# A change to a kernel

A Trainium2 kernel in raw Bass. Each change is traced through the code before it is run; then its result is given, and at the end why.

## The inputs

From the reference program:

~~~python
kernel_name = 'mk_conv_preact_d1_conv_nchw256_r4_664ca6'
_drawn_inputs = setup_inputs
def setup_inputs(seed: int=0):
    np.random.seed(seed)
    _w = jnp.asarray
    def _rec_inputs():
        import jax
        import jax.numpy as jnp
        _gk = jax.random.key(seed)
        x = -0.0003929 + 0.9999 * jax.random.normal(jax.random.fold_in(_gk, 1), (16, 64, 16, 16), jnp.float32)
        return x
    x = _rec_inputs()
    def _L0_conv_setup():
        import jax, jax.numpy as jnp
        import numpy as np
        HEADS = 8
        DIM_HEAD = 16
        DIM = 64
        HIDDEN = HEADS * DIM_HEAD
        EPS = 1e-05
        def group_norm(x, w, b, groups, eps=EPS):
            B, C, H, W = x.shape
            xg = x.reshape(B, groups, C // groups, H, W)
            mu = xg.mean(axis=(2, 3, 4), keepdims=True)
            var = xg.var(axis=(2, 3, 4), keepdims=True)
            xg = (xg - mu) * jax.lax.rsqrt(var + eps)
            x = xg.reshape(B, C, H, W)
            return x * w[None, :, None, None] + b[None, :, None, None]
        key = jax.random.key(seed)
        ks = jax.random.split(key, 4)
        B, H, W = (16, 16, 16)
        x = jax.random.normal(ks[0], (B, DIM, H, W), dtype=jnp.float32)
        qkv_w = jax.random.normal(ks[1], (3 * HIDDEN, DIM), dtype=jnp.float32) * 0.02
        qkv_b = jnp.zeros((3 * HIDDEN,), dtype=jnp.float32)
        out_w = jax.random.normal(ks[2], (DIM, HIDDEN), dtype=jnp.float32) * 0.02
        out_b = jnp.zeros((DIM,), dtype=jnp.float32)
        gn1_w = jnp.ones((DIM,), dtype=jnp.float32)
        gn1_b = jnp.zeros((DIM,), dtype=jnp.float32)
        gn2_w = jnp.ones((DIM,), dtype=jnp.float32)
        gn2_b = jnp.zeros((DIM,), dtype=jnp.float32)
        return {'x': x, 'gn1_w': gn1_w, 'gn1_b': gn1_b, 'qkv_w': qkv_w, 'qkv_b': qkv_b, 'out_w': out_w, 'out_b': out_b, 'gn2_w': gn2_w, 'gn2_b': gn2_b}
    _L0_conv_all = _L0_conv_setup()
    _L0_conv_in = {k: v for k, v in _L0_conv_all.items() if k in ('gn1_w', 'gn1_b', 'qkv_w', 'qkv_b', 'out_w', 'out_b', 'gn2_w', 'gn2_b')}
    del _L0_conv_all
    return {'x': x, 'L0_conv_gn1_w': _L0_conv_in['gn1_w'], 'L0_conv_gn1_b': _L0_conv_in['gn1_b'], 'L0_conv_qkv_w': _L0_conv_in['qkv_w'], 'L0_conv_qkv_b': _L0_conv_in['qkv_b'], 'L0_conv_out_w': _L0_conv_in['out_w'], 'L0_conv_out_b': _L0_conv_in['out_b'], 'L0_conv_gn2_w': _L0_conv_in['gn2_w'], 'L0_conv_gn2_b': _L0_conv_in['gn2_b']}
def setup_inputs(seed=0):
    import zlib
    import numpy as np
    out = dict(_drawn_inputs(seed))
    spreads = {'L0_conv_gn1_w': (1.0, 0.6),
     'L0_conv_gn1_b': (0.0, 0.507),
     'L0_conv_qkv_b': (0.0, 0.1),
     'L0_conv_out_b': (0.0, 0.1),
     'L0_conv_gn2_w': (1.0, 0.2),
     'L0_conv_gn2_b': (0.0, 0.1)}
    factors = {'L0_conv_qkv_w': 3.233}
    for name, (base, spread) in spreads.items():
        noise = np.random.default_rng([zlib.crc32(name.encode()), seed]).standard_normal(out[name].shape)
        drawn = base * np.exp(spread * noise) if base else spread * noise
        out[name] = jnp.asarray(drawn.astype(out[name].dtype))
    for name, factor in factors.items():
        out[name] = (out[name] * factor).astype(out[name].dtype)
    return out
~~~

## The kernel

This version passes the check below. Parts that the changes do not touch are left out, as marked.

~~~python
import numpy as np
import concourse.bass as bass
import concourse.mybir as mybir
from contextlib import ExitStack
F32 = mybir.dt.float32
F32R = mybir.dt.float32r
ALU = mybir.AluOpType
ACT = mybir.ActivationFunctionType
AX = mybir.AxisListType
IMAGES, CHANNELS, SIDE = 16, 64, 16
PIX = SIDE * SIDE
HEADS, DIM = 8, 16
HIDDEN = HEADS * DIM
PAIRS = IMAGES // 2
P = 2 * CHANNELS
CHUNKS = PIX // 128
BLOCKS = 2 * CHUNKS
GROUPS = 32
GROUP_CH = CHANNELS // GROUPS
EPS = 1e-5
QSCALE = DIM ** -0.5
GROUPED = ((0, 1), (1, 4), (4, 8))
LAST = len(GROUPED) - 1
DMA = 16
GN1_W, GN1_B, OUT_B, GN2_W, GN2_B, LOW_ROW, PARAMS = range(7)
TILE = 64
TILES = HIDDEN // TILE
CENTER, AVG_IMAGE, MATRICES = slice(0, P), slice(P, 2 * P), 2 * P + TILE
HEAD_MASK = slice(2 * P, 2 * P + TILE)
Q, KV = slice(0, HIDDEN), slice(HIDDEN, 3 * HIDDEN)
FOLDS = CHANNELS + 1
IMAGE_SIZE = CHANNELS * PIX
EARLY = 2
DIRECT = 4
WARM = (7, 4, 7, 4, 6, 1)
def attention_kernel(nc, x, params, weights, b_qkv, matrices, out):
    ctx = ExitStack()
    with ctx:
        def sb(name, shape, dt=F32):
            return ctx.enter_context(nc.sbuf_tensor(name, shape, dt))
        def sem(name):
            return ctx.enter_context(nc.semaphore(name))
        def bank(name, shape):
            return ctx.enter_context(nc.psum_tensor(name, shape, F32))
        x_sb = sb("x_sb", [P, PAIRS, PIX])
        par_avg = sb("par_avg", [P, PARAMS + P])
        par, avg_group = par_avg[:, 0:PARAMS], par_avg[:, PARAMS:PARAMS + P]
        mats = sb("mats", [P, MATRICES])
        w_all = sb("w_all", [P, 3 * HIDDEN + FOLDS])
        w_f, wo_sb = w_all[:, 0:3 * HIDDEN], w_all[:, 3 * HIDDEN:]
        brow = sb("brow", [P, 3 * HIDDEN])
        bhigh = sb("bhigh", [P, 3 * HIDDEN], F32R)
        bsplit = sb("bsplit", [P, 3 * HIDDEN], F32R)
        ones = sb("ones", [P, 128], F32R)
# ... lines 55 to 57 left out
        dev = sb("dev", [P, PAIRS])
        dev2 = sb("dev2", [P, PAIRS])
        gvar = sb("gvar", [P, PAIRS])
        minus_mean_x = sb("minus_mean_x", [P, PAIRS])
        scaled_mean = sb("scaled_mean", [P, PAIRS])
        pow_in = sb("pow_in", [P, 2, PAIRS])
        rstd = sb("rstd", [P, 2, PAIRS])
        minus_half = sb("minus_half", [P, PAIRS])
        coef_a = sb("coef_a", [P, PAIRS])
        mean_a = sb("mean_a", [P, PAIRS])
        coef_b = sb("coef_b", [P, PAIRS])
# ... lines 69 to 86 left out
        obc = sb("obc", [P, 1])
# ... lines 88 to 97 left out
        kv_ps = [bank(f"kv_ps{u}", [128, 2, CHUNKS, 2, HEADS, DIM]) for u in range(2)]
        q_ps = bank("q_ps", [128, 2, 2, PIX])
        o_ps = [bank(f"o_ps{u}", [128, 512]) for u in range(2)]
        MEAN, VAR = PIX + 2 * TILE, PIX + 2 * TILE + 1
        AVG, OBC = 512 - 2 * PAIRS, 512 - 2 * PAIRS - 1
        gavg_banks = (o_ps[0], o_ps[1], o_ps[1])
        x_in = [sem(f"x_in{n}") for n in range(len(GROUPED))]
        par_in, mats_in, w_in, b_in = (sem(n) for n in ("par_in", "mats_in", "w_in", "b_in"))
        half_ready, b_zero, ones_ready, scales_ready = sem("half_ready"), sem("b_zero"), sem("ones_ready"), sem("scales_ready")
        w_ready, bhigh_ready, b_ready = sem("w_ready"), sem("bhigh_ready"), sem("b_ready")
        wsum_step, wsum_ready = sem("wsum_step"), sem("wsum_ready")
        obc_ready = sem("obc_ready")
        xstat_ready, xmv_ready, gavg_done = sem("xstat_ready"), sem("xmv_ready"), sem("gavg_done")
        dev_ready, dev2_ready, gvar_ready = sem("dev_ready"), sem("dev2_ready"), sem("gvar_ready")
        mean_x_ready, scaled_ready = sem("mean_x_ready"), sem("scaled_ready")
        pow_ready, rstd_ready, mean_a_ready = sem("pow_ready"), sem("rstd_ready"), sem("mean_a_ready")
        pow0_ready, rstd0_ready, mean_r_ready = sem("pow0_ready"), sem("rstd0_ready"), sem("mean_r_ready")
        coef_ready, rest_ready = sem("coef_ready"), sem("rest_ready")
# ... lines 116 to 132 left out
        def folded(image):
            return slice(image * FOLDS, (image + 1) * FOLDS)
        def o_of(p):
            if p == PAIRS - 1:
                return kv_ps[(p - 1) % 2][:, 0, :, :, :, :].rearrange("p c t g d -> p (c t g d)")
            return o_ps[p % 2][:]
# ... lines 139 to 144 left out
        def context_of(p):
            return o_of(p)[:, PIX:PIX + 2 * TILE].rearrange("p (i d) -> p i d", i=2)
        def there(p):
            return 0 <= p < PAIRS
        def wait(eng, semaphore, value):
            if value > 0:
                eng.wait_ge(semaphore, value)
        def group_of(p):
            return next(g for g, (a, b) in enumerate(GROUPED) if p < b)
        def of(tensor, p):
            return tensor[:, p:p + 1]
        block = ctx.enter_context(nc.Block())
        @block.sync
        def _(sp):
            x_pair = x.rearrange("(p b) c n -> p (b c) n", b=2)
            o_pair = out.rearrange("(p b) c n -> p (b c) n", b=2)
            for n, (a, b) in enumerate(GROUPED):
                sp.dma_start(x_sb[:, a:b, :], x_pair[a:b].rearrange("p c n -> c p n")).then_inc(x_in[n], DMA)
                if n == 0:
                    sp.dma_start(w_all[:, 0:3 * HIDDEN + CHANNELS], weights).then_inc(w_in, DMA)
            for p in range(PAIRS):
                sp.wait_ge(res_ready, p + 1)
                sp.dma_start(o_pair[p], res[:, p, :]).then_inc(stored, DMA)
            sp.wait_ge(stored, DMA * PAIRS)
        @block.gpsimd
        def _(pool):
            nc.gpsimd.memset(brow[:], 0.0).then_inc(b_zero, 1)
            nc.gpsimd.memset(minus_half[:], -0.5).then_inc(half_ready, 1)
            nc.gpsimd.memset(scales[:].bitcast(F32), QSCALE).then_inc(scales_ready, 1)
            def group_rstd(g):
                a, b = GROUPED[g]
                pool.wait_ge(pow_ready, g + 1)
                nc.gpsimd.tensor_tensor(rstd[:, 1, a:b], pow_in[:, 1, a:b], minus_half[:, a:b],
                                        ALU.pow).then_inc(rstd_ready, 1)
            def residual_rstd():
                pool.wait_ge(pow0_ready, 1)
                nc.gpsimd.tensor_tensor(rstd[:, 0, :], pow_in[:, 0, :], minus_half[:],
                                        ALU.pow).then_inc(rstd0_ready, 1)
            def key_sums(p):
                if not 0 <= p < PAIRS - 1:
                    return
                r = p % 2
                pool.wait_ge(kexp_ready, p + 1)
                wait(pool, tree_step, 3 * p)
                e = ek[:, r, :].rearrange("p (g d) -> p g d", d=DIM)
                nc.gpsimd.tensor_tensor(tree[:], e[:, :, 0:8], e[:, :, 8:16], ALU.add).then_inc(tree_step, 1)
                pool.wait_ge(tree_step, 3 * p + 1)
                nc.gpsimd.tensor_tensor(tree2[:], tree[:, :, 0:4], tree[:, :, 4:8],
                                        ALU.add).then_inc(tree_step, 1)
                pool.wait_ge(tree_step, 3 * p + 2)
                wait(pool, ksum_ready, p)
                nc.gpsimd.tensor_tensor(tree3[:], tree2[:, :, 0:2], tree2[:, :, 2:4],
                                        ALU.add).then_inc(tree_step, 1)
                pool.wait_ge(tree_step, 3 * p + 3)
                wait(pool, rks_ready, p - 1)
                nc.gpsimd.tensor_tensor(ks[:, r, :], tree3[:, :, 0], tree3[:, :, 1],
                                        ALU.add).then_inc(ksum_ready, 1)
            def gn2_scale(p):
                if not there(p):
                    return
                r = p % 2
                pool.wait_ge(ve_ready, p + 1)
                wait(pool, coef_o_ready, p - 1)
                nc.gpsimd.tensor_tensor(orstd[:, r:r + 1], ve[:, r:r + 1], minus_half[:, 0:1],
                                        ALU.pow).then_inc(gn2_ready, 1)
            def residual(p):
                if not there(p):
                    return
                pool.wait_ge(rest_ready, 1)
                shift = of(rest0, p)
                if p < DIRECT:
                    pool.wait_ge(bias_o_ready, p + 1)
                    shift = of(bias_o, p % 2)
                nc.gpsimd.tensor_scalar(skip[:, p, :], x_sb[:, p, :], of(coef_p, p), shift,
                                        ALU.mult, ALU.add).then_inc(skip_ready, 1)
            pool.wait_ge(half_ready, 1)
            group_rstd(0)
            group_rstd(1)
            key_sums(0)
            key_sums(1)
            key_sums(2)
            group_rstd(2)
            residual_rstd()
            for i in range(3, PAIRS - 1):
                gn2_scale(i - 3)
                residual(i - 3)
                key_sums(i)
            gn2_scale(PAIRS - 4)
            for p in range(PAIRS - 4, PAIRS):
# ... lines 234 to 236 left out
        @block.scalar
        def _(act):
            act.dma_start(par_avg[:], params).then_inc(par_in, DMA)
            act.wait_ge(b_zero, 1)
            act.dma_start(brow[0:97:32, :], b_qkv).then_inc(b_in, DMA)
            act.dma_start(mats[:], matrices).then_inc(mats_in, DMA)
            act.preload_act_table(ACT.Exp)
            def bias_high():
                act.wait_ge(b_in, DMA)
                nc.scalar.activation(bhigh[:], brow[:], ACT.Copy).then_inc(bhigh_ready, 1)
            def affine(p):
                if not EARLY <= p < PAIRS:
                    return
                act.wait_ge(coef_ready, group_of(p) + 1)
                for image in range(2):
                    wait(act, kv_done[image], p - 1)
                    wait(act, q_done[image], p - 1)
                nc.scalar.activation(xn[:, p % 2, :], x_sb[:, p, :], ACT.Identity, bias=of(coef_b, p),
                                     scale=of(coef_a, p)).then_inc(xn_ready[p % 2], 1)
            def key_exp(p):
                if not there(p):
                    return
                r = p % 2
                act.wait_ge(ksub_ready, p + 1)
                nc.scalar.activation(ek[:, r, :], ek[:, r, :], ACT.Exp).then_inc(kexp_ready, 1)
            def query_exp(p):
                if not there(p):
                    return
                r = p % 2
                act.wait_ge(qmax_ready, p + 1)
                wait(act, out_done, p - 2)
                wait(act, rq_ready, p - 2)
                for image in range(2):
                    last = nc.scalar.activation(eq[:, p % 3, image, :], q_ps[:, image, 0, :], ACT.Exp,
                                                bias=nqmax[:, r, image:image + 1],
                                                accum_out=qs[:, p % 3, image:image + 1])
                last.then_inc(qexp_ready, 1)
# ... lines 274 to 284 left out
            def squares(p):
                if not there(p):
                    return
                r = p % 2
                act.wait_ge(out_done, p + 1)
                act.wait_ge(nb_ready, p + 1)
                wait(act, var_done, p - 1)
                nc.scalar.activation(osq[:, r, :], o_of(p)[:, 0:PIX], ACT.Square, bias=of(nb, r),
                                     accum_out=of(ssq, r)).then_inc(ssq_ready, 1)
            def centred(p):
# ... lines 295 to 297 left out
                if p - 2 >= DIRECT:
                    act.wait_ge(res_ready, p - 1)
                nc.scalar.activation(oc[:, r, :], o_of(p)[:, 0:PIX], ACT.Identity,
                                     bias=of(nb, r)).then_inc(oc_ready, 1)
            bias_high()
            key_exp(0)
            query_exp(0)
            for i in range(1, PAIRS - 1):
                affine(i + 1)
                fold_copy(i - 2)
                key_exp(i)
                squares(i - 2)
                centred(i - 2)
                query_exp(i)
            key_exp(PAIRS - 1)
# ... lines 313 to 323 left out
        def _(pe):
            def warm_up(count, to):
                for n in range(count):
                    nc.tensor.matmul(to, ones[:], ones[:].unsqueeze(1).broadcast_to([P, 4, 128]),
                                     start=True, stop=True, skip_group_check=True)
            def group_average(g):
                a, b = GROUPED[g]
                pe.wait_ge(xmv_ready, g + 1)
                if g == 2:
                    pe.wait_ge(pow_ready, 2)
                    pe.wait_ge(obc_ready, 1)
                ins = nc.tensor.matmul(gavg_banks[g][:, AVG:AVG + 2 * (b - a)], avg_group,
                                       xmv[:, a:b, :], start=True, stop=True, skip_group_check=True)
                if g == 1:
                    pe.wait_ge(mats_in, DMA)
                    ins = nc.tensor.matmul(gavg_banks[g][:, OBC:OBC + 1], mats[:, CENTER],
                                           par[:, OUT_B:OUT_B + 1], start=True, stop=True,
                                           skip_group_check=True)
                ins.then_inc(gavg_done, 1)
            def bias(p):
                r = p % 2
                wait(pe, vs_ready, p - 1)
                pe.wait_ge(b_ready, 1)
                for image in range(2):
                    nc.tensor.matmul(kv_ps[r][:, image, :, :, :, :], ones[rows(image), :],
                                     bsplit[rows(image), KV].unsqueeze(1).broadcast_to(
                                         [CHANNELS, CHUNKS, 2 * HIDDEN]),
                                     start=True, stop=False, skip_group_check=True)
            def keys_values(p):
                if not there(p):
                    return
                r = p % 2
                pe.wait_ge(xn_ready[r], p // 2 + 1)
                for chunk in range(CHUNKS):
                    for image in range(2):
# ... lines 359 to 364 left out
            def queries(p):
# ... lines 366 to 370 left out
                pe.wait_ge(w_ready, 1)
                pe.wait_ge(scales_ready, 1)
                for image in range(2):
                    nc.tensor.matmul(q_ps[:, image, 0, :], bsplit[rows(image), Q], scales[rows(image), 0:PIX],
# ... lines 375 to 378 left out
            def context(p):
                if not there(p):
                    return
                r = p % 2
                pe.wait_ge(vs_ready, p + 1)
                if p < PAIRS - 1:
                    if p - 2 < DIRECT:
                        wait(pe, res_ready, p - 1)
                    else:
                        pe.wait_ge(ve_ready, p - 1)
                if p < 2:
                    pe.wait_ge(pow_ready, 2 * p + 1)
                for image in range(2):
                    for chunk in range(CHUNKS):
                        for t in range(TILES):
                            part = slice(t * TILE, (t + 1) * TILE)
# ... lines 395 to 401 left out
            def folds(p):
                if not there(p):
                    return
                pe.wait_ge(ctxm_ready, p + 1)
                wait(pe, wsum_ready, 1)
                for image in range(2):
                    for t in range(TILES):
                        part = slice(t * TILE, (t + 1) * TILE)
                        nc.tensor.matmul(o_of(p)[part, folded(image)], ctxm[part, image, :], wo_sb[part, :],
                                         start=(image == 0), stop=True,
                                         skip_group_check=True).then_inc(fold_done, 1)
            def means(p):
                if not there(p):
                    return
                r = p % 2
                pe.wait_ge(fold_ready, p + 1)
                for image in range(2):
                    nc.tensor.matmul(o_of(p)[rows(image), MEAN:MEAN + 1],
                                           qs[:, p % 3, image:image + 1].broadcast_to([HIDDEN, CHANNELS]),
                                           fold[:, r, image, CHANNELS:FOLDS], start=True, stop=True,
                                           skip_group_check=True)
            def outputs(p):
                if not there(p):
                    return
                r = p % 2
                pe.wait_ge(fold_ready, p + 1)
                pe.wait_ge(qexp_ready, p + 1)
                for image in range(2):
                    ins = nc.tensor.matmul(o_of(p)[rows(image), 0:PIX], fold[:, r, image, 0:CHANNELS],
                                           eq[:, p % 3, image, :], start=True, stop=True, skip_group_check=True)
                ins.then_inc(out_done, 1)
            def variance(p):
                if not there(p):
                    return
                r = p % 2
                pe.wait_ge(ssq_ready, p + 1)
                if p < DIRECT:
                    pass
                elif p < PAIRS - 3:
                    pe.wait_ge(oc_ready, p - DIRECT + 1)
                elif p < PAIRS - 1:
                    pe.wait_ge(qexp_ready, PAIRS)
                else:
                    pe.wait_ge(vs_ready, PAIRS)
                nc.tensor.matmul(var_of(p), mats[:, AVG_IMAGE], of(ssq, r),
                                 start=True, stop=True, skip_group_check=True).then_inc(var_done, 1)
            early = kv_ps[1][:, 0, :, :, :, :]
            pe.wait_ge(ones_ready, 1)
            warm_up(WARM[0], early)
            pe.wait_ge(par_in, DMA)
            group_average(0)
            warm_up(WARM[1], early)
            bias(0)
            pe.wait_ge(w_in, DMA)
            keys_values(0)
            group_average(1)
            queries(0)
            warm_up(WARM[2], early)
            bias(1)
            keys_values(1)
            queries(1)
            warm_up(WARM[3], o_ps[0][:])
            for i in range(1, PAIRS - 1):
                folds(i - 2)
                if i > 1:
                    queries(i)
                means(i - 2)
                outputs(i - 2)
                bias(i + 1)
                keys_values(i + 1)
                variance(i - 2)
                if i == 1:
                    group_average(2)
                context(i - 1)
            folds(PAIRS - 3)
            queries(PAIRS - 1)
            pe.wait_ge(ve_ready, PAIRS - 3)
            warm_up(WARM[4], o_of(PAIRS - 2))
            context(PAIRS - 2)
            means(PAIRS - 3)
            outputs(PAIRS - 3)
            warm_up(WARM[5], kv_ps[0][:, 1, :, :, :, :])
            context(PAIRS - 1)
            folds(PAIRS - 2)
            variance(PAIRS - 3)
# ... lines 487 to 492 left out
            variance(PAIRS - 1)
        @block.vector
        def _(dve):
            nc.vector.memset(ones[:].bitcast(F32), 1.0).then_inc(ones_ready, 1)
            def raw_stats(p):
                dve.wait_ge(x_in[group_of(p)], DMA)
                nc.vector.bn_stats(xstat[:, p, :], x_sb[:, p, :]).then_inc(xstat_ready, 1)
            def channel_moments(g):
                a, b = GROUPED[g]
                for p in range(a, b):
                    dve.wait_ge(xstat_ready, p + 1)
                    ins = nc.vector.bn_aggr(xmv[:, p, :], xstat[:, p, :])
                ins.then_inc(xmv_ready, 1)
            def group_variance(g):
                a, b = GROUPED[g]
                avg = gavg_banks[g][:, AVG:AVG + 2 * (b - a)].rearrange("p (a t) -> p a t", t=2)
                dve.wait_ge(gavg_done, g + 1)
                nc.vector.tensor_tensor(dev[:, a:b], xmv[:, a:b, 0], avg[:, :, 0],
                                        ALU.subtract).then_inc(dev_ready, 1)
                nc.vector.tensor_scalar(minus_mean_x[:, a:b], avg[:, :, 0], -1.0, None,
                                        ALU.mult).then_inc(mean_x_ready, 1)
                dve.wait_ge(dev_ready, g + 1)
                if b - a == 1:
                    nc.vector.tensor_scalar(gvar[:, a:b], dev[:, a:b], dev[:, a:b], avg[:, 0, 1:2], ALU.mult,
                                            ALU.add).then_inc(gvar_ready, 1)
                else:
                    nc.vector.tensor_tensor(dev2[:, a:b], dev[:, a:b], dev[:, a:b],
                                            ALU.mult).then_inc(dev2_ready, 1)
                    dve.wait_ge(dev2_ready, g)
                    nc.vector.tensor_tensor(gvar[:, a:b], dev2[:, a:b], avg[:, :, 1],
                                            ALU.add).then_inc(gvar_ready, 1)
                dve.wait_ge(gvar_ready, g + 1)
                nc.vector.tensor_scalar(pow_in[:, 1, a:b], gvar[:, a:b], 1.0 + EPS, EPS * EPS,
                                        ALU.mult, ALU.add).then_inc(pow_ready, 1)
                dve.wait_ge(mean_x_ready, g + 1)
                dve.wait_ge(par_in, DMA)
                nc.vector.tensor_scalar(scaled_mean[:, a:b], minus_mean_x[:, a:b], par[:, GN1_W:GN1_W + 1],
                                        None, ALU.mult).then_inc(scaled_ready, 1)
            def group_coefficients(g):
                a, b = GROUPED[g]
                dve.wait_ge(rstd_ready, g + 1)
                dve.wait_ge(scaled_ready, g + 1)
                if b - a == 1:
                    nc.vector.tensor_scalar(coef_a[:, a:b], rstd[:, 1, a:b], par[:, GN1_W:GN1_W + 1], None,
                                            ALU.mult)
                    nc.vector.tensor_scalar(coef_b[:, a:b], rstd[:, 1, a:b], scaled_mean[:, a:b],
                                            par[:, GN1_B:GN1_B + 1], ALU.mult,
                                            ALU.add).then_inc(coef_ready, 1)
                else:
                    nc.vector.tensor_tensor(mean_a[:, a:b], rstd[:, 1, a:b], scaled_mean[:, a:b],
                                            ALU.mult).then_inc(mean_a_ready, 1)
                    nc.vector.tensor_scalar(coef_a[:, a:b], rstd[:, 1, a:b], par[:, GN1_W:GN1_W + 1], None,
                                            ALU.mult)
                    dve.wait_ge(mean_a_ready, g)
                    nc.vector.tensor_scalar(coef_b[:, a:b], mean_a[:, a:b], par[:, GN1_B:GN1_B + 1], None,
                                            ALU.add).then_inc(coef_ready, 1)
            def residual_variance():
                nc.vector.tensor_scalar(pow_in[:, 0, :], gvar[:], EPS, None, ALU.add).then_inc(pow0_ready, 1)
            def residual_coefficients():
                dve.wait_ge(rstd0_ready, 1)
                nc.vector.tensor_tensor(mean_r[:], rstd[:, 0, :], minus_mean_x[:],
                                        ALU.mult).then_inc(mean_r_ready, 1)
                nc.vector.tensor_scalar(coef_p[:], rstd[:, 0, :], 1.0, None, ALU.add)
                dve.wait_ge(mean_r_ready, 1)
                nc.vector.tensor_scalar(rest0[:], mean_r[:], par[:, GN2_B:GN2_B + 1], None,
                                        ALU.add).then_inc(rest_ready, 1)
            def affine(p):
                dve.wait_ge(coef_ready, group_of(p) + 1)
                nc.vector.tensor_scalar(xn[:, p, :], x_sb[:, p, :], of(coef_a, p), of(coef_b, p), ALU.mult,
                                        ALU.add).then_inc(xn_ready[p], 1)
            def prepare_weights():
                dve.wait_ge(w_in, DMA)
                nc.vector.tensor_scalar(w_f[:, Q], w_f[:, Q], QSCALE, None, ALU.mult).then_inc(w_ready, 1)
            def sum_output_weights():
                nc.vector.tensor_reduce(wo_sb[:, CHANNELS:FOLDS], wo_sb[:, 0:CHANNELS], AX.X,
                                        ALU.add).then_inc(wsum_step, 1)
            def mean_output_weights():
                dve.wait_ge(wsum_step, 1)
                nc.vector.tensor_scalar(wo_sb[:, CHANNELS:FOLDS], wo_sb[:, CHANNELS:FOLDS], 1.0 / IMAGE_SIZE,
                                        None, ALU.mult).then_inc(wsum_ready, 1)
            def prepare_bias():
                dve.wait_ge(bhigh_ready, 1)
                nc.vector.scalar_tensor_tensor(out=bsplit[:], in0=bhigh[:].bitcast(F32),
                                               scalar=par[:, LOW_ROW:LOW_ROW + 1], in1=brow[:],
                                               op0=ALU.mult, op1=ALU.add).then_inc(b_ready, 1)
# ... lines 578 to 584 left out
            def key_max(p):
                if not there(p):
                    return
                for image in range(2):
                    dve.wait_ge(kv_done[image], p + 1)
                wait(dve, ksub_ready, p)
                nc.vector.tensor_reduce(kmx[:], half_of(p, 0), AX.X, ALU.max).then_inc(kmax_ready, 1)
            def key_shift(p):
                if not there(p):
                    return
                r = p % 2
                dve.wait_ge(kmax_ready, p + 1)
                wait(dve, ctx_done, TILES * (p - 1))
                nc.vector.tensor_tensor(per_head(ek[:, r, :]), half_of(p, 0), spread(kmx[:]),
                                        ALU.subtract).then_inc(ksub_ready, 1)
            def query_max(p):
                if not there(p):
                    return
                for image in range(2):
                    dve.wait_ge(q_done[image], p + 1)
                wait(dve, qexp_ready, p - 1)
                nc.vector.tensor_reduce(nqmax[:, p % 2, :], q_ps[:, :, 0, :], AX.X, ALU.max,
                                        negate=True).then_inc(qmax_ready, 1)
            def key_norm(p):
                if not there(p):
                    return
                dve.wait_ge(ksum_ready, p + 1)
                wait(dve, vs_ready, p)
                nc.vector.reciprocal(rks[:], ks[:, p % 2, :]).then_inc(rks_ready, 1)
# ... lines 614 to 619 left out
            def scale_values(p):
                if not there(p):
                    return
                r = p % 2
                dve.wait_ge(rks_ready, p + 1)
                wait(dve, ctx_done, TILES * (p - 1))
                nc.vector.tensor_tensor(per_head(vs[:, r, :]), half_of(p, 1), spread(rks[:]),
                                        ALU.mult).then_inc(vs_ready, 1)
            def query_norm(p):
                if not there(p):
                    return
                r = p % 2
                dve.wait_ge(qexp_ready, p + 1)
                wait(dve, fold_ready, p - 1)
                nc.vector.reciprocal(rq[:, r, :], qs[:, p % 3, :]).then_inc(rq_ready, 1)
            def mask_context(p):
                if not there(p):
                    return
                r = p % 2
                dve.wait_ge(ctx_done, TILES * (p + 1))
                wait(dve, fold_done, 2 * TILES * p)
                nc.vector.tensor_tensor(ctxm[:], context_of(p),
                                        mats[:, HEAD_MASK].unsqueeze(1).broadcast_to([P, 2, TILE]),
                                        ALU.mult).then_inc(ctxm_ready, 1)
            def output_bias():
                dve.wait_ge(gavg_done, 2)
                nc.vector.tensor_copy(obc[:], gavg_banks[1][:, OBC:OBC + 1]).then_inc(obc_ready, 1)
            def minus_mean(p):
                if not there(p):
                    return
                r = p % 2
                wait(dve, obc_ready, 1)
                dve.wait_ge(out_done, p + 1)
                if p - 2 < DIRECT:
# ... lines 654 to 659 left out
            def variance_eps(p):
                if not there(p):
                    return
                r = p % 2
                dve.wait_ge(var_done, p + 1)
                wait(dve, gn2_ready, p - 1)
                nc.vector.tensor_scalar(of(ve, r), var_of(p), 1.0 / PIX, EPS, ALU.mult,
                                        ALU.add).then_inc(ve_ready, 1)
            def output_scale(p):
# ... lines 669 to 674 left out
                if p < DIRECT:
# ... lines 676 to 678 left out
                    nc.vector.tensor_scalar(of(bias_o, r), of(coef_o, r), of(nb, r), of(rest0, p), ALU.mult,
                                            ALU.add).then_inc(bias_o_ready, 1)
            def finish(p):
                if not there(p):
                    return
# ... lines 684 to 691 left out
                nc.vector.scalar_tensor_tensor(out=res[:, p, :], in0=centre, scalar=of(coef_o, r),
                                               in1=skip[:, p, :], op0=ALU.mult,
                                               op1=ALU.add).then_inc(res_ready, 1)
            raw_stats(0)
            channel_moments(0)
            group_variance(0)
            prepare_bias()
            group_coefficients(0)
            affine(0)
            for p in range(1, 4):
                raw_stats(p)
            channel_moments(1)
            prepare_weights()
            key_max(0)
            group_variance(1)
            key_shift(0)
            group_coefficients(1)
            affine(1)
            query_max(0)
            output_bias()
            sum_output_weights()
            raw_stats(4)
            mean_output_weights()
            key_max(1)
            key_shift(1)
            key_norm(0)
            scale_values(0)
            query_max(1)
            for p in range(5, PAIRS):
                raw_stats(p)
            channel_moments(2)
            query_norm(0)
            for i in range(2, PAIRS - 1):
                key_max(i)
                variance_eps(i - 3)
                mask_context(i - 2)
                if i == 3:
                    group_coefficients(2)
                    residual_coefficients()
                key_shift(i)
                output_scale(i - 3)
                key_norm(i - 1)
                scale_values(i - 1)
                finish(i - 3)
                minus_mean(i - 2)
                query_max(i)
                query_norm(i - 1)
                if i == 2:
                    group_variance(2)
                    residual_variance()
            key_max(PAIRS - 1)
            variance_eps(PAIRS - 4)
            mask_context(PAIRS - 3)
            key_shift(PAIRS - 1)
            query_max(PAIRS - 1)
            key_norm(PAIRS - 2)
# ... lines 748 to 769 left out
def kernel(**inputs):
    import concourse.bacc as bacc
    from concourse.bass_utils import run_bass_kernel_spmd
    arr = {k: np.ascontiguousarray(v) for k, v in inputs.items()}
# ... lines 774 to 780 left out
    matrices = np.concatenate([np.eye(P) - image, image, heads], axis=1).astype(np.float32)
    data = {
        "x": arr["x"].reshape(IMAGES, CHANNELS, PIX),
        "params": np.concatenate([params, group.astype(np.float32)], axis=1),
        "weights": np.concatenate([np.concatenate([arr["L0_conv_qkv_w"].T] * 2), arr["L0_conv_out_w"].T], axis=1),
        "b_qkv": np.stack([arr["L0_conv_qkv_b"]] * 4),
        "matrices": matrices,
    }
    nc = bacc.Bacc("TRN2", target_bir_lowering=False, num_devices=1)
    args = [nc.dram_tensor(n + "_dram", a.shape, mybir.dt.from_np(a.dtype), kind="ExternalInput").ap()
            for n, a in data.items()]
    out = nc.dram_tensor("out_dram", (IMAGES, CHANNELS, PIX), F32, kind="ExternalOutput").ap()
# ... lines 793 to 796 left out
~~~

## The check

Each version is built for the chip and then run in the instruction-level simulator with its race detector on. The run must end, and the outputs must be finite and agree with the reference within bounds. A version can fail by a data race, a semaphore race, a deadlock, NaN or inf, wrong values, a read of memory that it has not written, or a refusal by the build. The simulator fills memory that was never written with NaN and refuses most reads of bytes that still belong to an earlier tile.

## Change 1, to the kernel above

~~~diff
--- before.py
+++ after.py
@@ -19,8 +19,8 @@
 GROUP_CH = CHANNELS // GROUPS
 EPS = 1e-5
 QSCALE = DIM ** -0.5
-GROUPED = ((0, 1), (1, 4), (4, 8))
-LAST = len(GROUPED) - 1
+LOADED = ((0, 1), (1, 2), (2, 4), (4, 8))
+GROUPED = ((0, 2), (2, 4), (4, 8))
 DMA = 16
 GN1_W, GN1_B, OUT_B, GN2_W, GN2_B, LOW_ROW, PARAMS = range(7)
 TILE = 64
@@ -32,7 +32,7 @@
 IMAGE_SIZE = CHANNELS * PIX
 EARLY = 2
 DIRECT = 4
-WARM = (7, 4, 7, 4, 6, 1)
+WARM = (8, 4, 3, 4, 5, 6, 1)
 def attention_kernel(nc, x, params, weights, b_qkv, matrices, out):
     ctx = ExitStack()
     with ctx:
@@ -101,9 +101,9 @@
         MEAN, VAR = PIX + 2 * TILE, PIX + 2 * TILE + 1
         AVG, OBC = 512 - 2 * PAIRS, 512 - 2 * PAIRS - 1
         gavg_banks = (o_ps[0], o_ps[1], o_ps[1])
-        x_in = [sem(f"x_in{n}") for n in range(len(GROUPED))]
+        x_in = [sem(f"x_in{n}") for n in range(len(LOADED))]
         par_in, mats_in, w_in, b_in = (sem(n) for n in ("par_in", "mats_in", "w_in", "b_in"))
-        half_ready, b_zero, ones_ready, scales_ready = sem("half_ready"), sem("b_zero"), sem("ones_ready"), sem("scales_ready")
+        half_ready, ones_ready, scales_ready = sem("half_ready"), sem("ones_ready"), sem("scales_ready")
         w_ready, bhigh_ready, b_ready = sem("w_ready"), sem("bhigh_ready"), sem("b_ready")
         wsum_step, wsum_ready = sem("wsum_step"), sem("wsum_ready")
         obc_ready = sem("obc_ready")
@@ -151,6 +151,8 @@
                 eng.wait_ge(semaphore, value)
         def group_of(p):
             return next(g for g, (a, b) in enumerate(GROUPED) if p < b)
+        def load_of(p):
+            return next(n for n, (a, b) in enumerate(LOADED) if p < b)
         def of(tensor, p):
             return tensor[:, p:p + 1]
         block = ctx.enter_context(nc.Block())
@@ -158,36 +160,45 @@
         def _(sp):
             x_pair = x.rearrange("(p b) c n -> p (b c) n", b=2)
             o_pair = out.rearrange("(p b) c n -> p (b c) n", b=2)
-            for n, (a, b) in enumerate(GROUPED):
+            for n, (a, b) in enumerate(LOADED):
                 sp.dma_start(x_sb[:, a:b, :], x_pair[a:b].rearrange("p c n -> c p n")).then_inc(x_in[n], DMA)
-                if n == 0:
+                if n == 2:
                     sp.dma_start(w_all[:, 0:3 * HIDDEN + CHANNELS], weights).then_inc(w_in, DMA)
+            sp.dma_start(mats[:], matrices).then_inc(mats_in, DMA)
             for p in range(PAIRS):
                 sp.wait_ge(res_ready, p + 1)
                 sp.dma_start(o_pair[p], res[:, p, :]).then_inc(stored, DMA)
             sp.wait_ge(stored, DMA * PAIRS)
         @block.gpsimd
         def _(pool):
-            nc.gpsimd.memset(brow[:], 0.0).then_inc(b_zero, 1)
+            nc.gpsimd.memset(ones[:].bitcast(F32), 1.0).then_inc(ones_ready, 1)
             nc.gpsimd.memset(minus_half[:], -0.5).then_inc(half_ready, 1)
             nc.gpsimd.memset(scales[:].bitcast(F32), QSCALE).then_inc(scales_ready, 1)
+            def first_rstd():
+                a, b = GROUPED[0]
+                pool.wait_ge(pow_ready, 1)
+                nc.gpsimd.tensor_tensor(rstd[:, 1, a:b], pow_in[:, 1, a:b], minus_half[:, a:b],
+                                        ALU.pow).then_inc(rstd_ready, 1)
+            def first_residual_rstd():
+                a, b = GROUPED[0]
+                pool.wait_ge(pow0_ready, 1)
+                nc.gpsimd.tensor_tensor(rstd[:, 0, a:b], pow_in[:, 0, a:b], minus_half[:, a:b],
+                                        ALU.pow).then_inc(rstd0_ready, 1)
             def group_rstd(g):
                 a, b = GROUPED[g]
+                pool.wait_ge(pow0_ready, g + 1)
                 pool.wait_ge(pow_ready, g + 1)
-                nc.gpsimd.tensor_tensor(rstd[:, 1, a:b], pow_in[:, 1, a:b], minus_half[:, a:b],
+                nc.gpsimd.tensor_tensor(rstd[:, :, a:b], pow_in[:, :, a:b],
+                                        minus_half[:, a:b].unsqueeze(1).broadcast_to([P, 2, b - a]),
                                         ALU.pow).then_inc(rstd_ready, 1)
-            def residual_rstd():
-                pool.wait_ge(pow0_ready, 1)
-                nc.gpsimd.tensor_tensor(rstd[:, 0, :], pow_in[:, 0, :], minus_half[:],
-                                        ALU.pow).then_inc(rstd0_ready, 1)
-            def key_sums(p):
-                if not 0 <= p < PAIRS - 1:
-                    return
+            def first_key_sums(p):
                 r = p % 2
                 pool.wait_ge(kexp_ready, p + 1)
                 wait(pool, tree_step, 3 * p)
                 e = ek[:, r, :].rearrange("p (g d) -> p g d", d=DIM)
                 nc.gpsimd.tensor_tensor(tree[:], e[:, :, 0:8], e[:, :, 8:16], ALU.add).then_inc(tree_step, 1)
+            def key_sums(p):
+                r = p % 2
                 pool.wait_ge(tree_step, 3 * p + 1)
                 nc.gpsimd.tensor_tensor(tree2[:], tree[:, :, 0:4], tree[:, :, 4:8],
                                         ALU.add).then_inc(tree_step, 1)
@@ -218,15 +229,16 @@
                 nc.gpsimd.tensor_scalar(skip[:, p, :], x_sb[:, p, :], of(coef_p, p), shift,
                                         ALU.mult, ALU.add).then_inc(skip_ready, 1)
             pool.wait_ge(half_ready, 1)
-            group_rstd(0)
+            first_rstd()
             group_rstd(1)
-            key_sums(0)
-            key_sums(1)
-            key_sums(2)
+            first_residual_rstd()
+            for p in range(3):
+                first_key_sums(p)
+                key_sums(p)
             group_rstd(2)
-            residual_rstd()
             for i in range(3, PAIRS - 1):
                 gn2_scale(i - 3)
+                first_key_sums(i)
                 residual(i - 3)
                 key_sums(i)
             gn2_scale(PAIRS - 4)
@@ -237,9 +249,7 @@
         @block.scalar
         def _(act):
             act.dma_start(par_avg[:], params).then_inc(par_in, DMA)
-            act.wait_ge(b_zero, 1)
-            act.dma_start(brow[0:97:32, :], b_qkv).then_inc(b_in, DMA)
-            act.dma_start(mats[:], matrices).then_inc(mats_in, DMA)
+            act.dma_start(brow[:], b_qkv).then_inc(b_in, DMA)
             act.preload_act_table(ACT.Exp)
             def bias_high():
                 act.wait_ge(b_in, DMA)
@@ -302,10 +312,14 @@
             bias_high()
             key_exp(0)
             query_exp(0)
-            for i in range(1, PAIRS - 1):
-                affine(i + 1)
+            affine(2)
+            key_exp(1)
+            affine(3)
+            query_exp(1)
+            for i in range(2, PAIRS - 1):
                 fold_copy(i - 2)
                 key_exp(i)
+                affine(i + 2)
                 squares(i - 2)
                 centred(i - 2)
                 query_exp(i)
@@ -331,10 +345,9 @@
                 pe.wait_ge(xmv_ready, g + 1)
                 if g == 2:
                     pe.wait_ge(pow_ready, 2)
-                    pe.wait_ge(obc_ready, 1)
                 ins = nc.tensor.matmul(gavg_banks[g][:, AVG:AVG + 2 * (b - a)], avg_group,
                                        xmv[:, a:b, :], start=True, stop=True, skip_group_check=True)
-                if g == 1:
+                if g == 2:
                     pe.wait_ge(mats_in, DMA)
                     ins = nc.tensor.matmul(gavg_banks[g][:, OBC:OBC + 1], mats[:, CENTER],
                                            par[:, OUT_B:OUT_B + 1], start=True, stop=True,
@@ -388,6 +401,8 @@
                         pe.wait_ge(ve_ready, p - 1)
                 if p < 2:
                     pe.wait_ge(pow_ready, 2 * p + 1)
+                if p == 1:
+                    pe.wait_ge(obc_ready, 1)
                 for image in range(2):
                     for chunk in range(CHUNKS):
                         for t in range(TILES):
@@ -452,35 +467,37 @@
             group_average(0)
             warm_up(WARM[1], early)
             bias(0)
+            group_average(1)
+            warm_up(WARM[2], early)
             pe.wait_ge(w_in, DMA)
             keys_values(0)
-            group_average(1)
-            queries(0)
-            warm_up(WARM[2], early)
             bias(1)
             keys_values(1)
+            queries(0)
+            warm_up(WARM[3], o_ps[0][:])
             queries(1)
-            warm_up(WARM[3], o_ps[0][:])
-            for i in range(1, PAIRS - 1):
+            warm_up(WARM[4], o_ps[0][:])
+            bias(2)
+            keys_values(2)
+            context(0)
+            group_average(2)
+            for i in range(2, PAIRS - 1):
                 folds(i - 2)
-                if i > 1:
-                    queries(i)
+                queries(i)
                 means(i - 2)
                 outputs(i - 2)
                 bias(i + 1)
                 keys_values(i + 1)
+                context(i - 1)
                 variance(i - 2)
-                if i == 1:
-                    group_average(2)
-                context(i - 1)
             folds(PAIRS - 3)
             queries(PAIRS - 1)
             pe.wait_ge(ve_ready, PAIRS - 3)
-            warm_up(WARM[4], o_of(PAIRS - 2))
+            warm_up(WARM[5], o_of(PAIRS - 2))
             context(PAIRS - 2)
             means(PAIRS - 3)
             outputs(PAIRS - 3)
-            warm_up(WARM[5], kv_ps[0][:, 1, :, :, :, :])
+            warm_up(WARM[6], kv_ps[0][:, 1, :, :, :, :])
             context(PAIRS - 1)
             folds(PAIRS - 2)
             variance(PAIRS - 3)
@@ -493,9 +510,8 @@
             variance(PAIRS - 1)
         @block.vector
         def _(dve):
-            nc.vector.memset(ones[:].bitcast(F32), 1.0).then_inc(ones_ready, 1)
             def raw_stats(p):
-                dve.wait_ge(x_in[group_of(p)], DMA)
+                dve.wait_ge(x_in[load_of(p)], DMA)
                 nc.vector.bn_stats(xstat[:, p, :], x_sb[:, p, :]).then_inc(xstat_ready, 1)
             def channel_moments(g):
                 a, b = GROUPED[g]
@@ -512,18 +528,15 @@
                 nc.vector.tensor_scalar(minus_mean_x[:, a:b], avg[:, :, 0], -1.0, None,
                                         ALU.mult).then_inc(mean_x_ready, 1)
                 dve.wait_ge(dev_ready, g + 1)
-                if b - a == 1:
-                    nc.vector.tensor_scalar(gvar[:, a:b], dev[:, a:b], dev[:, a:b], avg[:, 0, 1:2], ALU.mult,
-                                            ALU.add).then_inc(gvar_ready, 1)
-                else:
-                    nc.vector.tensor_tensor(dev2[:, a:b], dev[:, a:b], dev[:, a:b],
-                                            ALU.mult).then_inc(dev2_ready, 1)
-                    dve.wait_ge(dev2_ready, g)
-                    nc.vector.tensor_tensor(gvar[:, a:b], dev2[:, a:b], avg[:, :, 1],
-                                            ALU.add).then_inc(gvar_ready, 1)
+                nc.vector.tensor_tensor(dev2[:, a:b], dev[:, a:b], dev[:, a:b],
+                                        ALU.mult).then_inc(dev2_ready, 1)
+                dve.wait_ge(dev2_ready, g + 1)
+                nc.vector.tensor_tensor(gvar[:, a:b], dev2[:, a:b], avg[:, :, 1],
+                                        ALU.add).then_inc(gvar_ready, 1)
                 dve.wait_ge(gvar_ready, g + 1)
                 nc.vector.tensor_scalar(pow_in[:, 1, a:b], gvar[:, a:b], 1.0 + EPS, EPS * EPS,
                                         ALU.mult, ALU.add).then_inc(pow_ready, 1)
+                nc.vector.tensor_scalar(pow_in[:, 0, a:b], gvar[:, a:b], EPS, None, ALU.add).then_inc(pow0_ready, 1)
                 dve.wait_ge(mean_x_ready, g + 1)
                 dve.wait_ge(par_in, DMA)
                 nc.vector.tensor_scalar(scaled_mean[:, a:b], minus_mean_x[:, a:b], par[:, GN1_W:GN1_W + 1],
@@ -532,24 +545,16 @@
                 a, b = GROUPED[g]
                 dve.wait_ge(rstd_ready, g + 1)
                 dve.wait_ge(scaled_ready, g + 1)
-                if b - a == 1:
-                    nc.vector.tensor_scalar(coef_a[:, a:b], rstd[:, 1, a:b], par[:, GN1_W:GN1_W + 1], None,
-                                            ALU.mult)
-                    nc.vector.tensor_scalar(coef_b[:, a:b], rstd[:, 1, a:b], scaled_mean[:, a:b],
-                                            par[:, GN1_B:GN1_B + 1], ALU.mult,
-                                            ALU.add).then_inc(coef_ready, 1)
-                else:
-                    nc.vector.tensor_tensor(mean_a[:, a:b], rstd[:, 1, a:b], scaled_mean[:, a:b],
-                                            ALU.mult).then_inc(mean_a_ready, 1)
-                    nc.vector.tensor_scalar(coef_a[:, a:b], rstd[:, 1, a:b], par[:, GN1_W:GN1_W + 1], None,
-                                            ALU.mult)
-                    dve.wait_ge(mean_a_ready, g)
-                    nc.vector.tensor_scalar(coef_b[:, a:b], mean_a[:, a:b], par[:, GN1_B:GN1_B + 1], None,
-                                            ALU.add).then_inc(coef_ready, 1)
-            def residual_variance():
-                nc.vector.tensor_scalar(pow_in[:, 0, :], gvar[:], EPS, None, ALU.add).then_inc(pow0_ready, 1)
+                nc.vector.tensor_tensor(mean_a[:, a:b], rstd[:, 1, a:b], scaled_mean[:, a:b],
+                                        ALU.mult).then_inc(mean_a_ready, 1)
+                nc.vector.tensor_scalar(coef_a[:, a:b], rstd[:, 1, a:b], par[:, GN1_W:GN1_W + 1], None,
+                                        ALU.mult)
+                dve.wait_ge(mean_a_ready, g + 1)
+                nc.vector.tensor_scalar(coef_b[:, a:b], mean_a[:, a:b], par[:, GN1_B:GN1_B + 1], None,
+                                        ALU.add).then_inc(coef_ready, 1)
             def residual_coefficients():
                 dve.wait_ge(rstd0_ready, 1)
+                dve.wait_ge(rstd_ready, len(GROUPED))
                 nc.vector.tensor_tensor(mean_r[:], rstd[:, 0, :], minus_mean_x[:],
                                         ALU.mult).then_inc(mean_r_ready, 1)
                 nc.vector.tensor_scalar(coef_p[:], rstd[:, 0, :], 1.0, None, ALU.add)
@@ -636,14 +641,16 @@
                 if not there(p):
                     return
                 r = p % 2
+                if p == 0:
+                    dve.wait_ge(mats_in, DMA)
                 dve.wait_ge(ctx_done, TILES * (p + 1))
                 wait(dve, fold_done, 2 * TILES * p)
                 nc.vector.tensor_tensor(ctxm[:], context_of(p),
                                         mats[:, HEAD_MASK].unsqueeze(1).broadcast_to([P, 2, TILE]),
                                         ALU.mult).then_inc(ctxm_ready, 1)
             def output_bias():
-                dve.wait_ge(gavg_done, 2)
-                nc.vector.tensor_copy(obc[:], gavg_banks[1][:, OBC:OBC + 1]).then_inc(obc_ready, 1)
+                dve.wait_ge(gavg_done, 3)
+                nc.vector.tensor_copy(obc[:], gavg_banks[2][:, OBC:OBC + 1]).then_inc(obc_ready, 1)
             def minus_mean(p):
                 if not there(p):
                     return
@@ -693,55 +700,56 @@
                                                in1=skip[:, p, :], op0=ALU.mult,
                                                op1=ALU.add).then_inc(res_ready, 1)
             raw_stats(0)
+            raw_stats(1)
             channel_moments(0)
+            prepare_bias()
             group_variance(0)
-            prepare_bias()
+            raw_stats(2)
+            raw_stats(3)
+            channel_moments(1)
             group_coefficients(0)
             affine(0)
-            for p in range(1, 4):
-                raw_stats(p)
-            channel_moments(1)
+            affine(1)
+            group_variance(1)
             prepare_weights()
             key_max(0)
-            group_variance(1)
             key_shift(0)
             group_coefficients(1)
-            affine(1)
             query_max(0)
-            output_bias()
-            sum_output_weights()
-            raw_stats(4)
-            mean_output_weights()
             key_max(1)
             key_shift(1)
+            raw_stats(4)
             key_norm(0)
             scale_values(0)
             query_max(1)
             for p in range(5, PAIRS):
                 raw_stats(p)
             channel_moments(2)
+            sum_output_weights()
             query_norm(0)
+            mean_output_weights()
             for i in range(2, PAIRS - 1):
                 key_max(i)
+                mask_context(i - 2)
+                key_shift(i)
                 variance_eps(i - 3)
-                mask_context(i - 2)
                 if i == 3:
                     group_coefficients(2)
-                    residual_coefficients()
-                key_shift(i)
-                output_scale(i - 3)
                 key_norm(i - 1)
                 scale_values(i - 1)
-                finish(i - 3)
-                minus_mean(i - 2)
-                query_max(i)
-                query_norm(i - 1)
                 if i == 2:
                     group_variance(2)
-                    residual_variance()
+                    output_bias()
+                if i == 3:
+                    residual_coefficients()
+                output_scale(i - 3)
+                query_max(i)
+                minus_mean(i - 2)
+                finish(i - 3)
+                query_norm(i - 1)
             key_max(PAIRS - 1)
+            mask_context(PAIRS - 3)
             variance_eps(PAIRS - 4)
-            mask_context(PAIRS - 3)
             key_shift(PAIRS - 1)
             query_max(PAIRS - 1)
             key_norm(PAIRS - 2)
@@ -783,7 +791,7 @@
         "x": arr["x"].reshape(IMAGES, CHANNELS, PIX),
         "params": np.concatenate([params, group.astype(np.float32)], axis=1),
         "weights": np.concatenate([np.concatenate([arr["L0_conv_qkv_w"].T] * 2), arr["L0_conv_out_w"].T], axis=1),
-        "b_qkv": np.stack([arr["L0_conv_qkv_b"]] * 4),
+        "b_qkv": np.where(c[:, None] % 32 == 0, arr["L0_conv_qkv_b"], 0).astype(np.float32),
         "matrices": matrices,
     }
     nc = bacc.Bacc("TRN2", target_bir_lowering=False, num_devices=1)
~~~

### Trace

**Step 1. Hunks in the diff's order.**
- Constants: `LOADED` (four loads) is new. `GROUPED` becomes (0,2),(2,4),(4,8), `LAST` goes, and `WARM` gets seven entries.
- Semaphores: `x_in` has four entries, and `b_zero` is removed.
- `load_of` is added.
- Sync queue: loads follow `LOADED`, weights go after load 2, and `mats` comes last.
- Pool: the `ones` memset moves here and the `brow` memset goes. `rstd` is computed for both rows in one instruction for g = 1, 2 and in two for g = 0. `key_sums` is split.
- Scalar: `brow` is loaded whole. The order becomes affine(2), key_exp(1), affine(3), query_exp(1), then `affine(i + 2)` in the loop, before `squares(i - 2)`.
- Tensor: the OBC matmul moves to g == 2, context(1) waits on `obc_ready`, the prologue is reordered, and `context(i - 1)` precedes `variance(i - 2)`.
- Vector: the `b - a == 1` branches go, `pow0_ready` is incremented per group, `residual_coefficients` waits on `rstd_ready` 3, a mats wait is added, `output_bias` waits on `gavg_done` 3, and the main order changes.
- Host: `b_qkv` is a masked array with one row per partition.

**Step 2. Loads, `ones` and `brow`.** raw_stats(p) waits `x_in[load_of(p)]`: p = 0, 1, 2, 3, 4 give 0, 1, 2, 2, 3, and each semaphore gets one DMA. `ones` is written on Pool with `ones_ready`, and the tensor queue waits on it before `warm_up(WARM[0], early)`. `brow[:]` is now wholly written by the DMA, so no memset needs ordering; `bias_high` waits `b_in`. The definition of `c` is in a left-out part of `kernel`, so the row count is not guessed at.

**Step 3. Do the per-group counts still match?** `dev2_ready` increments once per group and is waited at g + 1; `mean_a_ready` does the same. `pow0_ready` reaches 1, 2, 3, and group_rstd(1) waits for 2, group_rstd(2) for 3. `rstd_ready` reaches 1 in first_rstd, then 2 and 3. `residual_coefficients` waits `rstd0_ready` 1 and `rstd_ready` 3, so all of `rstd[:, 0, :]` is written before it is read. The Pool operands of the wide `pow` are [128, 2, b−a] in SBUF, with a step-0 broadcast on a free dimension. The counts agree.

**Step 4. The average banks.** Group 0 uses `o_ps[0]` columns 496..499; groups 1 and 2 use `o_ps[1]` from 496. Does group_average(2) overwrite group 1's averages while they are being read? `pe.wait_ge(pow_ready, 2)` comes after group 1's gvar instruction on the Vector queue, which reads them last. The later warm-ups on `o_ps[0]` follow keys_values(0), which waits `xn_ready[0]`, which lies behind `coef_ready` 1. The OBC column in `o_ps[1]` is read by output_bias, and context(1), the next writer of `o_ps[1]`, waits `obc_ready` 1 and `pow_ready` 3. Those reads are covered.

**Step 5. Prologue in queue order.** On Tensor: group_average(0), bias(0), group_average(1), keys_values(0), bias(1), keys_values(1), queries(0), queries(1), bias(2), keys_values(2), context(0), group_average(2). keys_values(2) needs `xn_ready[0]` 2, from Scalar's affine(2); that waits `coef_ready` 2, `kv_done` 1 and `q_done` 1, all met earlier. affine(3) needs `kv_done` 2 and `q_done` 2, from keys_values(1) and queries(1), both already issued. The first lines of `queries` are left out; as printed no cycle shows here. group_average(2) waits `xmv_ready` 3, from channel_moments(2), which Vector reaches after query_max(1).

**Step 6. Scalar loop, first trip, i = 2.** The order is fold_copy(0), key_exp(2), affine(4), squares(0), centred(0), query_exp(2). In affine(4) the printed line is `act.wait_ge(coef_ready, group_of(p) + 1)`. group_of(4): 4 < 2 no, 4 < 4 no, 4 < 8 yes, so g = 2 and the wait is `coef_ready` ≥ 3. Who supplies the third increment? Only `group_coefficients` increments `coef_ready`, once per call: calls 0 and 1 are in the Vector prologue, and call 2 sits under `if i == 3:` in the Vector loop.

**Step 7. Vector loop up to that call.** Trip i = 2: key_max(2), mask_context(0), key_shift(2), variance_eps(−1) returns, key_norm(1), scale_values(1), group_variance(2), output_bias, query_max(2), minus_mean(0), query_norm(1). query_norm(1) needs `qexp_ready` 2, from query_exp(1), which Scalar issued before its loop. Trip i = 3: key_max(3), mask_context(1), key_shift(3), then `variance_eps(i - 3)`, that is variance_eps(0), and only after it group_coefficients(2). variance_eps(0) is not skipped, since there(0) is true, and it runs `dve.wait_ge(var_done, p + 1)`, value 1.

**Step 8. Who supplies `var_done` 1?** variance(0) on Tensor, in its trip i = 2, with `pe.wait_ge(ssq_ready, p + 1)`, value 1. `ssq_ready` comes from `squares`, whose first call, squares(0), stands behind affine(4) on the Scalar queue. The chain closes:
- Scalar stops at affine(4) until group_coefficients(2).
- Vector stops at variance_eps(0), ahead of group_coefficients(2), until variance(0).
- Tensor stops at variance(0) until squares(0).
- squares(0) is behind affine(4).

Could some queue slip past its wait? Each engine has its own instruction stream and synchronises with the others only through semaphores, as the Trainium skill's architecture page, The Big Picture, states; it describes the Scalar and Vector queues as strict FIFO on the PSUM page. So affine(4)'s wait holds back squares(0), and variance_eps(0)'s wait holds back group_coefficients(2).

**Step 9. Does an unseen line break the cycle, and was it present before?** The cycle uses only printed lines: affine, squares, variance, variance_eps, group_coefficients and the three loops. The left-out Scalar lines after the loop come later in the same stream. A stop sooner, in fold_copy(0), for instance, would also be a hang. In the old order affine(4) was `affine(i + 1)` at i = 3, after squares(0) of trip 2, so variance(0) could finish first. Moving affine one trip earlier created the cycle; `group_coefficients(2)` was not moved ahead of `variance_eps(0)`.

**Step 10. Remaining places.** The mats readers are covered: group_average(2) waits `mats_in` before variance uses the matrix, and mask_context(0) waits itself. `first_key_sums(p)` keeps its `kexp_ready` wait. No earlier race or value fault appears in the printed lines, and no operand there looks illegal.

**Step 11. Weighing.** The cycle holds on every schedule, since it depends only on queue order and counts. No earlier fault was found. The forecast is that the run stops with Scalar at affine(4), Vector at variance_eps(0) and Tensor at variance(0): a deadlock.

Verdict before the run: it deadlocks (chance of passing: 2 in 100).

### Result

The version deadlocked.

~~~text
DeadlockException: Deadlock detected!
simulate(): machine quiescent with 11 timeline(s) still parked — deadlock:
  Core 0: DVE waits for PE, PE waits for ACT, ACT waits for DVE.
  Core 0: DVE is stuck at I-912 (TensorScalarPtr, kernel.py:673): var_done (Sem157) is 0 and must be >= 1. PE I-503 (Matmult, kernel.py:461) would add 1, but PE is stuck at it; 7 more instructions would add to it.
  Core 0: PE is stuck at I-503 (Matmult, kernel.py:461): ssq_ready (Sem155) is 0 and must be >= 1. ACT I-249 (Activation, kernel.py:302) would add 1, but comes 4 instructions after I-244, where ACT is stuck; 7 more instructions would add to it.
  Core 0: ACT is stuck at I-244 (EventSemaphore, just before kernel.py:264): coef_ready (Sem131) is 2 and must be >= 3. DVE I-918 (TensorScalarPtr, kernel.py:553) would add 1, but comes 4 instructions after I-912, where DVE is stuck.
  Core 0: PL is stuck at I-121 (TensorTensor, kernel.py:219): ve_ready (Sem158) is 0 and must be >= 1. DVE I-912 (TensorScalarPtr, kernel.py:673) would add 1, but DVE is stuck at it; 7 more instructions would add to it.
  Core 0: SP is stuck at I-59 (DMACopy, kernel.py:170): res_ready (Sem163) is 0 and must be >= 1. DVE I-945 (TensorScalarPtr, kernel.py:699) would add 1, but comes 21 instructions after I-912, where DVE is stuck; 7 more instructions would add to it.
~~~

## Trying a fix

Step 8 found this cycle: Vector I-912 is variance_eps(0) on var_done 0, Tensor I-503 is variance(0) on ssq_ready 0, and Scalar I-244 opens affine(4) with coef_ready 2 of 3. Vector I-918 must come before I-912; affine(4) keeps its new place.

~~~diff
--- before.py
+++ after.py
@@ -733,7 +733,7 @@
                 mask_context(i - 2)
                 key_shift(i)
-                variance_eps(i - 3)
                 if i == 3:
                     group_coefficients(2)
+                variance_eps(i - 3)
                 key_norm(i - 1)
                 scale_values(i - 1)
~~~

group_coefficients(2) needs rstd_ready 3. Pool gives it after key_sums(2) and group_variance(2), whose inputs come from trip 2 and from key_exp(2), ahead of affine(4). Then squares(0), variance(0) and variance_eps(0) can follow. context(2) needs res_ready 1 from finish(0), which waits for nothing behind context(2) in the printed lines. No count changes. The remaining risk is a race or wait in left-out lines, such as minus_mean, hidden until now by the hang. Chance of passing: 88 in 100.

The patched version passed the check.

The pass confirms that this reordering breaks the ring; it was not run on a chip. It cures the fault and keeps `affine(i + 2)`, but variance_eps(0) now also stands behind the `rstd_ready` 3 wait. By the printed waits, issuing affine(4) after squares(0) would break the ring too. The forecast misplaces group_variance(2)'s inputs: channel_moments(2) and group_average(2) stand before the loops, not in trip 2.

## Why change 1 failed

The rule comes from the code and a skill page: waits hold an engine's in-order stream, and the page calls the ScalarE and VectorE queues strict FIFO. Before the change, squares(0) stood ahead of affine(4) on the Scalar queue, so its result never depended on the third group's coefficients. A chip with these streams would hang as well (not run).

The trace in hindsight. The forecast was right, and by the true cause. Steps 6 to 8 decided it and hold. Step 9 rightly names what the change moved: the old kernel reached affine(4) at i = 3 through `affine(i + 1)`.

Step 5 left the hidden lines of `queries` open and step 9 those of `fold_copy`. The message shows that neither stopped the run earlier, and the patched version ran to its end through both. Step 2 left the row count of `c` open; the patched version's pass settles that the bias load is accepted and its values agree.

To carry over. When a call that waits is moved earlier in one engine's stream, work out the semaphore value it waits for, find the increment that supplies it, and check whether the waits ahead of that increment lead to work that now stands behind the moved call.
